# A change to a kernel

A Trainium2 kernel in raw Bass. Each change is traced through the code before it is run; then its result is given, and at the end why.

## The inputs

The reference program's inputs, by name, type and shape:

~~~text
x: float32 [6250, 256]
src: int32 [100000]
dst: int32 [100000]
edge_attr_3: float32 [100000, 3]
L0_gnn_W: float32 [256, 256]
L0_gnn_a_src: float32 [8, 32]
L0_gnn_a_dst: float32 [8, 32]
L0_gnn_edge_W: float32 [256, 3]
L0_gnn_edge_b: float32 [256]
L0_gnn_bias: float32 [256]
L0_mix_w_norm1: float32 [256]
L0_mix_w_qkv: float32 [256, 768]
L0_mix_w_out: float32 [256, 256]
L0_mix_b_out: float32 [256]
L0_mix_w_norm2: float32 [256]
L0_ffn_Wg: float32 [8, 256]
L0_ffn_bg: float32 [8]
L0_ffn_W1: float32 [8, 1024, 256]
L0_ffn_b1: float32 [8, 1024]
L0_ffn_W2: float32 [8, 256, 1024]
L0_ffn_b2: float32 [8, 256]
~~~

## The kernel

This version passes the check below. Parts that the changes do not touch are left out, as marked.

~~~python
from contextlib import ExitStack
import numpy as np
import concourse.bass as bass
from concourse import mybir
ALU = mybir.AluOpType
ACT = mybir.ActivationFunctionType
AX = mybir.AxisListType
F32 = mybir.dt.float32
BF16 = mybir.dt.bfloat16
I32 = mybir.dt.int32
P = 128
D = 256
KC = D // P
HEADS = 8
HD = D // HEADS
N = 6250
NT = 50
NP = NT * P
LAST = N // P
# ... lines 20 to 27 left out
NS = 440
SG = 4
QUAD = 4
TILES = 2 * QUAD
NQ = NS // QUAD
NG = ET // TILES
# ... lines 34 to 37 left out
SUM_BANKS = 8
# ... lines 39 to 42 left out
LN_EPS = 1e-5
# ... lines 44 to 47 left out
RL = RC * P
# ... lines 49 to 58 left out
        self.home, self.at = home, 0
    def take(self, words, dtype=F32):
        lo, self.at = self.at, self.at + words
# ... lines 62 to 80 left out
    def sem(name):
        made.append(ctx.enter_context(nc.semaphore(name)))
        return made[-1]
# ... lines 84 to 115 left out
def pipeline(eng, n, stages, unroll=2, straight=0):
    stages = [(*stage, n)[:3] for stage in stages]
    far, near = (pick(lag for lag, _, _ in stages) for pick in (max, min))
    def turn(T, r, j):
        for lag, fn, tiles in stages:
            t = T - lag if isinstance(T, int) else T + (r - lag)
            if not isinstance(T, int) or 0 <= t < tiles:
                fn(t, (r - lag) % unroll, j + (r - lag) // unroll)
    first = -(-max(far + 4, straight) // unroll) * unroll
    end = min(tiles + min(lag, 0) for lag, _, tiles in stages) // unroll * unroll
    if straight:
        first = min(first, end)
# ... lines 128 to 135 left out
def moments(V, done, stats, mean, half, var):
    m0, m1, v0, v1 = (stats[:, :, j] for j in (1, 4, 2, 5))
    V.tensor_tensor(mean[:], m0, m1, ALU.add)
    V.tensor_tensor(half[:], m0, m1, ALU.subtract)
    done(V.tensor_tensor(var[:], v0, v1, ALU.add))
    V.tensor_scalar(mean[:], mean[:], 0.5, None, ALU.mult)
    done(V.tensor_scalar(half[:], half[:], 0.5, None, ALU.mult))
    done(V.tensor_tensor(half[:], half[:], half[:], ALU.mult))
    done(V.scalar_tensor_tensor(out=var[:], in0=var[:], scalar=1.0 / D, in1=half[:], op0=ALU.mult, op1=ALU.add))
def front(nc, c, io, wall, ms, r1, x_all, hrows, htab, xTtab, xntab, wparts, src, dst_i, attr, first_node, steps,
          block_row, tile_row, dst_in, attr_in, spare, dl, keys):
    with ExitStack() as ctx:
        sb = lambda name, shape, dt=F32: ctx.enter_context(nc.sbuf_tensor(name, shape, dt))
        sem = semaphores(nc, ctx)
        R = 4
        B = NT - 1
# ... lines 152 to 159 left out
        stats = pieces.take(NT * 6).rearrange("p (t n) -> p t n", n=6)
        mean, rstd, half, var = (pieces.take(NT) for _ in range(4))
# ... lines 162 to 183 left out
        var_ready, rstd_ready, ms_ready, r1_ready = sem("var_ready"), sem("rstd_ready"), sem("ms_ready"), sem("r1_ready")
# ... lines 185 to 191 left out
        by_head = lambda ap: ap.rearrange("p (h d) -> p h d", h=HEADS)
# ... lines 193 to 253 left out
        def _(pool):
            G = nc.gpsimd
# ... lines 256 to 260 left out
            G.tensor_scalar(middle, middle, -0.5, None, ALU.add).then_inc(middle_ready, 1)
            pool.wait_ge(var_ready, 1)
            G.tensor_tensor(rstd, half, c.minus_half[:].broadcast_to([P, NT]), ALU.pow).then_inc(rstd_ready, 1)
            pool.wait_ge(ms_ready, 1)
            G.tensor_tensor(r1[:], ms[:], c.minus_half[:].broadcast_to([P, NT]), ALU.pow).then_inc(r1_ready, 1)
# ... lines 266 to 276 left out
        def _(dve):
            V, step = nc.vector, Steps()
            def done(ins):
                ins.then_inc(plan_step, 1)
                dve.wait_ge(plan_step, step.last())
# ... lines 282 to 291 left out
            V.tensor_tensor(ew_parts[:, 2, :], ew_rest, ew_parts[:, 1, :], ALU.subtract).then_inc(ew_ready, 1)
# ... lines 293 to 305 left out
            V.tensor_scalar(half, var, LN_EPS, None, ALU.add).then_inc(var_ready, 1)
# ... lines 307 to 341 left out
            every = lambda ap: ap[:, 0:B].unsqueeze(1).broadcast_to([P, SG, B])
# ... lines 343 to 365 left out
            def normalise(t, s, i):
                if again(t, R):
                    dve.wait_ge(xT_made, t - R + 1)
                    dve.wait_ge(xn_out[s], 16 * i)
                V.tensor_scalar(xn[:, s, :], x_all[:, bass.ds(t, 1)].rearrange("p o n -> p (o n)"),
                                mean[:, bass.ds(t, 1)], rstd[:, bass.ds(t, 1)], ALU.subtract, ALU.mult
                                ).then_inc(xn_ready, 1)
            def keep_rows_here(t, s, i):
                dve.wait_ge(proj_made, t + 1)
                dve.wait_ge(hrow_ready, t + 1)
                V.tensor_copy(rows_of(t), by_head(h_ps[s])[:, :, 0:HW]).then_inc(rows_ready, 1)
# ... lines 377 to 421 left out
        def _(act):
# ... lines 423 to 436 left out
            def copy_h(t, s, i):
# ... lines 438 to 440 left out
                nc.scalar.copy(by_head(hrow[:, s, :]), by_head(h_ps[s])[:, :, 1:HW + 1]).then_inc(hrow_ready, 1)
# ... lines 442 to 447 left out
def keep_rows(nc, act, g, first, mtab, msg, alpha, rows_in, rows_out, collected):
# ... lines 449 to 451 left out
    nc.scalar.copy(alpha[:, (AHEAD + g * TILES) * HEADS:(AHEAD + (g + 1) * TILES) * HEADS].rearrange(
                       "p (k h) -> p k h", k=TILES),
                   msg[:, s, :, :].rearrange("p k (h d) -> p k h d", h=HEADS)[:, :, :, HD]).then_inc(collected, 1)
def project_dense(nc, c, r1, wall, xTtab, qtab, htab, mtab, src, alpha, spare, msg, dst_i, attr, first_node, dl,
                  attr_parts, dlrows, keytab, block_row, bank_plan):
    with ExitStack() as ctx:
        sb = lambda name, shape, dt=F32: ctx.enter_context(nc.sbuf_tensor(name, shape, dt))
        sem = semaphores(nc, ctx)
# ... lines 460 to 466 left out
        scale = sb("scale", [P, 2])
        proj_made, neg_ready, v_ready, exp_ready, qk_ready = (
            sem("proj2_made"), sem("neg_ready"), sem("v_ready"), sem("exp_ready"), sem("qk_ready"))
# ... lines 470 to 475 left out
        after = sb("after", [P, SG])
# ... lines 477 to 482 left out
        ranks = used.take(NS + 1, I32)[0:1]
# ... lines 484 to 493 left out
        def _(sp):
# ... lines 495 to 515 left out
            sp.dma_start(keytab[0:1].rearrange("(o n) -> o n", o=1), c.minus_half[0:1, :]).then_inc(stored, 16)
# ... lines 517 to 533 left out
        def _(dve):
            V, step = nc.vector, Steps()
            def done(ins):
                ins.then_inc(plan_step, 1)
                dve.wait_ge(plan_step, step.last())
            V.memset(v[:, :, :, P:P + 1], 1.0).then_inc(one_ready, 1)
            def negative_part(t, s, i):
                if again(t, 2):
                    dve.wait_ge(exp_ready, t - 1)
                    dve.wait_ge(qk_ready, t - 1)
                V.tensor_copy(scale[:, s % 2:s % 2 + 1], r1[:, bass.ds(t, 1)]).then_inc(scale_ready, 1)
                dve.wait_ge(proj_made, t + 1)
                V.tensor_scalar(neg[:, s % 2, :], qk_ps[s % 2][:], 0.0, None, ALU.min).then_inc(neg_ready, 1)
            def feature_map(t, s, i):
                dve.wait_ge(exp_ready, t + 1)
# ... lines 549 to 590 left out
        def _(pe):
            def project(t, s, i):
                pe.wait_ge(xT_in[s], 16 * (i + 1))
                if again(t, 2):
                    pe.wait_ge(exp_ready, t - 1)
# ... lines 596 to 600 left out
            def sum_kv(t, s, i):
                first, last = (t == 0, t == LAST) if isinstance(t, int) else (False, False)
# ... lines 603 to 613 left out
            pe.wait_ge(exp_ready, NT)
# ... lines 615 to 619 left out
        def _(act):
            def evacuate(t, s, i):
# ... lines 622 to 625 left out
                nc.scalar.activation(v[:, s, :, 0:P], v_ps[s % 2].rearrange("p (c n) -> p c n", c=KC), ACT.Copy,
                                     scale=scale[:, s % 2:s % 2 + 1]).then_inc(v_ready, 1)
# ... lines 628 to 631 left out
                nc.scalar.activation(neg[:, s % 2, :], neg[:, s % 2, :], ACT.Exp, scale=scale[:, s % 2:s % 2 + 1]
                                     ).then_inc(exp_ready, 1)
# ... lines 634 to 640 left out
def mix_weights(nc, c, w_out, mix, ksum):
    with ExitStack() as ctx:
        sb = lambda name, shape, dt=F32: ctx.enter_context(nc.sbuf_tensor(name, shape, dt))
        sem = semaphores(nc, ctx)
        wo, kv, kvT, diag = sb("wo", [P, KC, D]), sb("kv", [P, KC, P]), sb("kvT", [P, KC, P]), sb("diag", [P, KC, P])
        sums = sb("k_sums", [P, KC])
# ... lines 647 to 658 left out
        def _(dve):
            nc.vector.memset(kv[:], 0.0).then_inc(kv_zero, 1)
            nc.vector.tensor_copy(sums[:], kv_ps[:, :, P]).then_inc(sums_ready, 1)
            dve.wait_ge(kv_zero, 1)
            for hd in range(HEADS):
                rows = slice(HD * hd % P, HD * hd % P + HD)
                nc.vector.tensor_copy(kv[rows, HD * hd // P, rows], kv_ps[rows, HD * hd // P, rows]).then_inc(kv_ready, 1)
# ... lines 666 to 689 left out
    _, blocks = nc.values_load_multi_w_load_instructions(block_row[0:1, bass.ds(q * QUAD, QUAD)], engines=[eng],
                                                         min_val=0, max_val=NT - 1,
                                                         skip_runtime_bounds_check_because=PLANNED)
    return blocks
def load_tiles(nc, eng, tile_row, q):
    _, tiles = nc.values_load_multi_w_load_instructions(tile_row[0:1, bass.ds(q * QUAD, QUAD)], engines=[eng],
# ... lines 696 to 700 left out
def spread_turns():
    turns = []
    for q in range(NQ):
        turn = max(q + 1, keep_turn(min(q, NG - 1)))
# ... lines 705 to 709 left out
def plan_banks(V, done, block_row, rows, ranks, plan):
    block, new, keep, before, rank, home = (rows[0:1, n, :] for n in range(6))
# ... lines 712 to 728 left out
        done(V.scalar_tensor_tensor(out=out, in0=keep, scalar=-float(SUM_BANKS), in1=home, op0=ALU.mult, op1=ALU.add))
def load_plan(nc, eng, plan, j, q, most):
    _, values = nc.values_load_multi_w_load_instructions(plan[0:1, j, bass.ds(q * QUAD, QUAD)], engines=[eng],
                                                         min_val=0, max_val=most,
                                                         skip_runtime_bounds_check_because=PLANNED)
# ... lines 734 to 740 left out
def score_edges_and_mix(nc, c, wparts, hrows, htab, mtab, attr_parts, dlrows, src, block_row, tile_row, alpha, s_src, msg, mix,
                        ksum, b_out, qtab, xntab, ytab, ss, keytab, key_rows, cuttab, cut_rows, cut, cuts_within):
    with ExitStack() as ctx:
        sb = lambda name, shape, dt=F32: ctx.enter_context(nc.sbuf_tensor(name, shape, dt))
        sem = semaphores(nc, ctx)
# ... lines 746 to 768 left out
        den, z = sb("den", [P, HEADS]), sb("z", [P, HEADS])
# ... lines 770 to 787 left out
        def _(sp):
# ... lines 789 to 808 left out
            def store_h(t, s, i):
                sp.wait_ge(h_ready, t + 1)
                sp.dma_start(ytab[bass.ds(t * P, P), :], h[:, s, :]).then_inc(h_out[s], 16)
# ... lines 812 to 817 left out
            for s in range(2):
                sp.wait_ge(h_out[s], 16 * len(range(s, NN, 2)))
# ... lines 820 to 878 left out
        def _(act):
            def distances(q):
# ... lines 881 to 883 left out
                nc.scalar.activation(away[:], dl_all[:, q % R, :], ACT.Abs, bias=minus_lane[:]).then_inc(away_ready, 1)
            def matches(q):
# ... lines 886 to 888 left out
                nc.scalar.activation(onehotT[:, q % 2, :, :].rearrange("p k e -> p (k e)"), away[:], ACT.Relu,
                                     bias=c.ones[:, 0:1], scale=-1.0).then_inc(onehotT_ready, 1)
# ... lines 891 to 917 left out
            def spread_s_src(T, s, i):
                for q in range(NQ):
                    if turns[q] == T:
                        tiles = load_tiles(nc, mybir.EngineType.Activation, tile_row, q)
# ... lines 922 to 926 left out
                        for k in range(QUAD):
                            nc.scalar.copy(s_src[:, q % SPREAD, 2 * k:2 * k + 2, :].rearrange("p e h -> p (e h)"),
                                           alpha[:, bass.ds((tiles[k] + AHEAD) * HEADS, 2 * HEADS)]).then_inc(spread, 1)
# ... lines 930 to 953 left out
        def _(dve):
# ... lines 955 to 976 left out
            def close(T, s, i):
                for q in range(NQ):
                    if turns[q] + 2 == T:
# ... lines 980 to 982 left out
                        mine = alpha[:, q * TILES * HEADS:(q + 1) * TILES * HEADS].rearrange("p (k h) -> p k h", k=TILES)
# ... lines 984 to 987 left out
            def normalise_q(t, s, i):
# ... lines 989 to 991 left out
                V.tensor_reduce(den[:], heads(qprod[:]), AX.X, ALU.add).then_inc(q_step, 1)
                dve.wait_ge(q_step, 4 * t + 2)
                V.tensor_scalar(den[:], den[:], ATT_EPS, None, ALU.add).then_inc(q_step, 1)
                dve.wait_ge(q_step, 4 * t + 3)
                V.reciprocal(z[:], den[:]).then_inc(q_step, 1)
# ... lines 997 to 999 left out
                V.tensor_tensor(heads(qz[:, s, :]), heads(q2[:, s, :]),
                                z[:].unsqueeze(2).broadcast_to([P, HEADS, HD]), ALU.mult).then_inc(qz_ready, 1)
# ... lines 1002 to 1020 left out
def softmax_numerators(nc, c, cut, cuts_within, alpha, a, most, ss):
    with ExitStack() as ctx:
        sb = lambda name, shape, dt=F32: ctx.enter_context(nc.sbuf_tensor(name, shape, dt))
        sem = semaphores(nc, ctx)
        top = sb("top", [P, RL])
# ... lines 1026 to 1032 left out
        below_ready, back, exp_ready, ms_ready = sem("below_ready"), sem("turned_back"), sem("num_exp_ready"), sem("ms2_ready")
# ... lines 1034 to 1043 left out
        def _(pe):
            for n, (g0, w) in enumerate(groups):
# ... lines 1046 to 1048 left out
                for t in range(w):
                    last = nc.tensor.transpose(c.ps[n % 4][:, t * P:(t + 1) * P], top[:, (g0 + t) * P:(g0 + t + 1) * P],
# ... lines 1051 to 1056 left out
            for d in range(2):
                pe.wait_ge(ends_ready, d + 1)
                lo = d * P
                nc.tensor.transpose(row_ps[0:1, lo:lo + P], (top[:, RL - 1:RL], most[:, 0:1])[d], c.ident[:]
# ... lines 1061 to 1064 left out
            for n, (g0, w) in enumerate(groups):
                pe.wait_ge(below_ready, n + 1)
                if n >= 4:
                    pe.wait_ge(exp_ready, n - 3)
# ... lines 1069 to 1073 left out
        def _(act):
            def order(n):
                g0, w = groups[n]
                nc.scalar.copy(top[:, g0 * P:(g0 + w) * P].rearrange("p (t h g) -> p t h g", t=w, g=RANGES),
# ... lines 1078 to 1085 left out
            for n, (g0, w) in enumerate(groups):
                act.wait_ge(back, n + 1)
                nc.scalar.activation(by_range[:, g0:g0 + w],
                                     c.ps[n % 4][:, 0:w * P].rearrange("p (t h g) -> p t h g", t=w, g=RANGES),
                                     ACT.Exp, scale=-1.0).then_inc(exp_ready, 1)
        @block.vector
        def _(dve):
            V, step = nc.vector, Steps()
            def done(ins):
                ins.then_inc(step_sem, 1)
                dve.wait_ge(step_sem, step.last())
# ... lines 1097 to 1099 left out
            for n, (g0, w) in enumerate(groups):
                lo, hi = g0 * P, (g0 + w) * P
                dve.wait_ge(copied, n + 1)
                done(V.tensor_tensor_scan(top[:, lo:hi], cut[:, lo:hi], a[:, lo:hi], -FAR if n == 0 else top[:, lo - 1:lo],
# ... lines 1104 to 1112 left out
            done(V.tensor_tensor_scan(top[:], cut[:, 0:RL], a, carry[:, 0:1], ALU.add, ALU.max))
            backward = cut[:, RL:0:-1], top[:, ::-1]
# ... lines 1115 to 1123 left out
            for g0, w in groups:
                part = slice(g0 * P, (g0 + w) * P)
                V.tensor_tensor(a[:, part], most[:, part], a[:, part], ALU.subtract).then_inc(below_ready, 1)
NN = NT - 1
def sum_messages(nc, c, mtab, tile_row, dl, bank_plan, alpha, acc, x, bias, w_norm2, r2, ytab):
    with ExitStack() as ctx:
        sb = lambda name, shape, dt=F32: ctx.enter_context(nc.sbuf_tensor(name, shape, dt))
        sem = semaphores(nc, ctx)
# ... lines 1132 to 1151 left out
        NM = 2 * NN
        @block.sync
        def _(sp):
            sp.dma_start(plan[:], bank_plan).then_inc(plan_in, 16)
            for j, row in enumerate((bias, w_norm2)):
                sp.dma_start(rows_sb[:, j, :], row.rearrange("(o d) -> o d", o=1).broadcast_to([P, D])
                             ).then_inc(setup_in, 16)
            def load_rows(q, s, i):
                tiles = load_tiles(nc, mybir.EngineType.SP, tile_row, q)
                if again(q, R):
                    sp.wait_ge(sums_made, QUAD * (q - R + 1))
                for k in range(QUAD):
                    sp.dma_start(msg[:, s, 2 * k:2 * k + 2, :], mtab[:, bass.ds(tiles[k], 2), :]).then_inc(rows_in[s], 16)
            def load_hx(t, s, i):
                if again(t, 2):
                    sp.wait_ge(y_ready, t - 1)
                for buf, table in ((h, ytab), (x2, x)):
                    sp.dma_start(buf[:, s, :], table[bass.ds(t * P, P), :]).then_inc(hx_in[s], 16)
            def store(t, s, i):
                sp.wait_ge(y_ready, t + 1)
                sp.dma_start(ytab[bass.ds(t * P, P), :], y[:, s, :]).then_inc(y_out[s], 16)
            pipeline(sp, NQ, [(0, load_rows), (0, mix_tile(load_hx), NM), (4, mix_tile(store), NM)], R)
            for s in range(2):
                sp.wait_ge(y_out[s], 16 * len(range(s, NN, 2)))
        @block.gpsimd
        def _(pool):
# ... lines 1178 to 1181 left out
            pipeline(pool, NN, [(0, add_bias)])
        @block.vector
        def _(dve):
            V = nc.vector
            V.memset(blank[:], 0.0).then_inc(zeroed, 1)
            V.memset(acc[:, :, 0:HX], 0.0).then_inc(zeroed, 1)
            def onehots(q, s, i):
                if again(q, R):
                    dve.wait_ge(sums_made, QUAD * (q - R + 1))
                V.tensor_tensor(onehot[:, s, :, :], c.lane16[:].unsqueeze(1).broadcast_to([P, TILES, P]),
                                dl[:, bass.ds(q * QUAD, QUAD), :].rearrange("p n e -> p (n e)").unsqueeze(2).broadcast_to(
                                    [P, TILES, P]), ALU.is_equal).then_inc(onehot_ready, 1)
            def weigh(q, s, i):
                dve.wait_ge(rows_in[s], QUAD * 16 * (i + 1))
                for k in range(2):
                    m = msg[:, s, 4 * k:4 * k + 4, :].rearrange("p e (h d) -> p e h d", h=HEADS)[:, :, :, 0:HD]
                    w = alpha[:, bass.ds((2 * q + k) * 4 * HEADS, 4 * HEADS)].rearrange("p (e h) -> p e h", e=4)
                    V.tensor_tensor(m, m, w.unsqueeze(3).broadcast_to([P, 4, HEADS, HD]), ALU.mult
# ... lines 1200 to 1219 left out
        def _(pe):
# ... lines 1221 to 1223 left out
            def reduce(q, s, i):
                mine = load_plan(nc, mybir.EngineType.PE, plan, 0, q, SUM_BANKS - 1)
                ahead = [(mine[0] + k) & (SUM_BANKS - 1) for k in range(1, QUAD + 1)]
# ... lines 1227 to 1232 left out
                for k in range(QUAD):
# ... lines 1234 to 1236 left out
                    for e in range(2):
                        last = nc.tensor.matmul(bank(mine[k]), onehot[:, s, 2 * k + e, :],
# ... lines 1239 to 1247 left out
        def _(act):
            def copy_weights(q, s, i):
                act.wait_ge(rows_in[s], QUAD * 16 * (i + 1))
                nc.scalar.copy(msg[:, s, :, :].rearrange("p k (h d) -> p k h d", h=HEADS)[:, :, :, HD], alpha[:, bass.ds(q * TILES * HEADS, TILES * HEADS)].rearrange(
                    "p (k h) -> p k h", k=TILES)).then_inc(weights_ready, 1)
            def place(u, b, blk):
                nc.scalar.copy(acc[:, bass.ds(blk, 1), 0:HX].rearrange("p o n -> p (o n)"), bank(b)
                               ).then_inc(placed, 1)
            def place_last(q, s, i):
                full = load_plan(nc, mybir.EngineType.Activation, plan, 2, q, SUM_BANKS - 1)
                blk = load_plan(nc, mybir.EngineType.Activation, plan, 3, q, NT - 1)
                for k in range(QUAD):
# ... lines 1260 to 1263 left out
                    place(u, full[k], blk[k])
# ... lines 1265 to 1270 left out
            act.wait_ge(sums_made, NS)
            act.wait_ge(placed, NS)
            place(NS, b, blk)
EXPERTS = 8
HIDDEN = 1024
HIC = HIDDEN // P
TOPK = 2
MT = (TOPK * N + EXPERTS * (P - 1)) // P
# ... lines 1279 to 1289 stand in the diff
        sem = semaphores(nc, ctx)
        gw, gb = sb("gw", [P, KC, EXPERTS]), sb("gb", [P, EXPERTS])
        late = EXPERTS - 2
        y = w2[:, late:, :, :].rearrange("p e c n -> p (e c n)")[:, 0:2 * PART * D].rearrange(
            "p (s t d) -> p s t d", s=2, t=PART)
        shared = sb("shared7", [P, PART, D])
        den, rec = sb("den7", [P, PART, HEADS]), sb("rec7", [P, PART, HEADS])
# ... lines 1297 to 1302 stand in the diff
        atf = sb("atf", [P, TOPK, PART])
        gap, one_plus = sb("gap", [P, PART]), sb("one_plus", [P, PART])
        probs = sb("probs", [P, TOPK, PART])
        expert_id, real = sb("expert_id", [P, EXPERTS]), sb("real", [P, 1])
        chosen, weighed = (sb(n, [P, TOPK, PART, EXPERTS]) for n in ("chosen", "weighed"))
        both16, before16 = sb("both16", [P, 2, PART * EXPERTS], BF16), sb("before16", [P, P], BF16)
        ones16 = sb("ones16", [P, P], BF16)
        part_sum, so_far = sb("part_sum", [P, EXPERTS]), sb("so_far", [P, EXPERTS])
        so_far16 = sb("so_far16", [P, 2, EXPERTS], BF16)
        region = sb("region", [P, EXPERTS])
        place, slot_f = sb("place", [P, PART, EXPERTS]), sb("slot_f", [P, TOPK, PART])
        slots = sb("slots", [P, PARTS, TOPK, PART], I32)
# ... lines 1315 to 1318 left out
        passed = shared[0:1, :, :].rearrange("p t d -> p (t d)")[:, 0:MT * EXPERTS].rearrange(
            "p (t e) -> p t e", e=EXPERTS)
        consts_in, numbered, iota_ready = sem("gate_in"), sem("nodes_numbered"), sem("route_iota")
        y_in, x1_out = [sem(f"y7_in{s}") for s in range(2)], [sem(f"x1_out{s}") for s in range(2)]
        pad_out, step_sem, x1_ready = sem("pad_out"), sem("finish_step"), sem("x1_ready")
        var_ready, rstd_ready, normed = sem("var7_ready"), sem("rstd7_ready"), sem("normed")
        turned, nT_ready, gate_made = sem("nT_made"), sem("nT_ready"), sem("gate_made")
        scores_ready, gap_ready, exp_ready = sem("scores_ready"), sem("gap_ready"), sem("exp8_ready")
        both_ready, ranked, slots_ready, ends_ready = (
            sem("both_ready"), sem("ranked"), sem("slots_ready"), sem("ends_ready"))
        counted, total_made = sem("counted8"), sem("total_made")
        scattered, = gather_semaphores(c, 1)
        block = ctx.enter_context(nc.Block())
        nT_ps = [c.ps[b] for b in range(4)]
# ... lines 1333 to 1351 stand in the diff
            load(1)
            sp.dma_start(out[NN * P:NP, :], c.zeros[:]).then_inc(pad_out, 16)
# ... lines 1354 to 1360 stand in the diff
                    sp.dma_start(w1[:, e], w1t[e].rearrange("(c p) n -> p c n", p=P)).then_inc(w1_in, 16)
                    if e < late:
                        sp.dma_start(w2[:, e], w2t[e].rearrange("(c p) n -> p c n", p=P)).then_inc(w2_in, 16)
            sp.wait_ge(normed, NN)
            for s in range(2):
                sp.wait_ge(x1_out[s], 16 * len(range(s, PARTS, 2)))
            for e in range(late, EXPERTS):
                sp.dma_start(w2[:, e], w2t[e].rearrange("(c p) n -> p c n", p=P)).then_inc(w2_in, 16)
# ... lines 1369 to 1374 left out
        def _(pool):
            G = nc.gpsimd
            G.iota(acc[:, 0:NN, XW - 1], [[P, NN]], base=0, channel_multiplier=1,
                   allow_small_or_imprecise_dtypes=True).then_inc(numbered, 1)
            G.iota(expert_id[:], [[1, EXPERTS]], base=0, channel_multiplier=0, allow_small_or_imprecise_dtypes=True)
            G.iota(region[:], [[CAP, EXPERTS]], base=0, channel_multiplier=0, allow_small_or_imprecise_dtypes=True)
            G.iota(real[:], [[0, 1]], base=0, channel_multiplier=1, allow_small_or_imprecise_dtypes=True)
            G.iota(tile_id[:], [[1, MT]], base=0, channel_multiplier=0, allow_small_or_imprecise_dtypes=True)
            G.memset(ones16[:], 1.0).then_inc(iota_ready, 1)
            pool.wait_ge(iota_ready, 1)
            G.affine_select(out=before16[:], in_=ones16[:], compare_op=ALU.is_gt, fill=0.0, base=0,
                            pattern=[[1, P]], channel_multiplier=-1).then_inc(iota_ready, 1)
            pool.wait_ge(numbered, 1)
# ... lines 1388 to 1426 stand in the diff
            pe.wait_ge(iota_ready, 2)
            def turn(m):
# ... lines 1429 to 1436 stand in the diff
                        last = nc.tensor.transpose(nT_ps[m % 4][:, lo:lo + P], acc[:, t, j * P:(j + 1) * P], c.ident[:])
                last.then_inc(turned, 1)
            def gate(m):
                n, first = pairs[m]
# ... lines 1441 to 1447 stand in the diff
                                                gw[:, j, :], start=(j == 0), stop=(j == KC - 1))
                last.then_inc(gate_made, 1)
            def rank(n):
# ... lines 1451 to 1474 stand in the diff
                             ).then_inc(total_made, 1)
        @block.vector
        def _(dve):
            V, step = nc.vector, Steps()
            def done(ins):
# ... lines 1480 to 1561 stand in the diff
            done(V.tensor_copy(end_row[:], ntiles[:]))
            dve.sem_inc(ends_ready, 1)
            done(V.tensor_scalar(count[:], count[:], P - 1.0, None, ALU.add))
            done(V.tensor_copy(ntiles_i[:], count[:]))
            done(V.tensor_single_scalar(ntiles_i[:], ntiles_i[:], 7, ALU.arith_shift_right))
            done(V.tensor_copy(ntiles[:], ntiles_i[:]))
            done(V.tensor_tensor_scan(tend[:], ntiles[:], zero[:, 0:EXPERTS], 0.0, ALU.add, ALU.add))
            done(V.tensor_tensor(tstart[:], tend[:], ntiles[:], ALU.subtract))
            done(V.scalar_tensor_tensor(out=first_row[:], in0=tstart[:], scalar=-float(P), in1=region[0:1, :],
                                        op0=ALU.mult, op1=ALU.add))
            V.tensor_copy(step_row[:, 0:1], first_row[:, 0:1])
            done(V.tensor_tensor(step_row[:, 1:], first_row[:, 1:], first_row[:, 0:EXPERTS - 1], ALU.subtract))
            over = lambda ap: ap.unsqueeze(1).broadcast_to([1, MT, EXPERTS])
            done(V.tensor_tensor(passed, over(tstart[:]), tile_id[:].unsqueeze(2).broadcast_to([1, MT, EXPERTS]),
                                 ALU.is_le))
            done(V.tensor_reduce(expert_f[:], passed, AX.X, ALU.add))
# ... lines 1578 to 1580 left out
            done(V.tensor_reduce(expert_f[:], passed, AX.X, ALU.add))
# ... lines 1582 to 1588 left out
def run_experts(nc, c, xs, out, space, w1, w1_in, w2, w2_in, b1t, b2, expert_row, row_of_tile):
    with ExitStack() as ctx:
        sb = lambda name, shape, dt=F32: ctx.enter_context(nc.sbuf_tensor(name, shape, dt))
        sem = semaphores(nc, ctx)
# ... lines 1593 to 1612 left out
        def _(sp):
            sp.dma_start(bias1[:], b1t).then_inc(bias_in, 16)
            sp.dma_start(bias2.rearrange("p e d -> p (e d)"),
                         b2.rearrange("e d -> (e d)").rearrange("(o n) -> o n", o=1).broadcast_to([P, EXPERTS * D])
# ... lines 1617 to 1725 left out
def build(nc, io):
    with ExitStack() as ctx:
        sb = lambda name, shape, dt=F32: ctx.enter_context(nc.sbuf_tensor(name, shape, dt))
        dram = lambda name, shape, dt=F32: nc.dram_tensor(name, shape, dt, kind="Internal").ap()
# ... lines 1730 to 1736 left out
        c.minus_half = sb("minus_half", [P, 1])
# ... lines 1738 to 1743 left out
        ytab = dram("ytab", [NP, D])
# ... lines 1745 to 1759 left out
        acc = big[:, 0:acc_words].rearrange("p (t n) -> p t n", t=NT)[:, :, 0:XW]
# ... lines 1761 to 1767 left out
        with ExitStack() as edge_ctx:
            sb = lambda name, shape, dt=F32: edge_ctx.enter_context(nc.sbuf_tensor(name, shape, dt))
            wparts = sb("wparts", [P, D], BF16)
            with ExitStack() as dense_ctx:
# ... lines 1772 to 1776 left out
                with nc.sbuf_tensor("x_all", [P, NT, D], F32) as x_all:
                    front(nc, c, io, wall, ms, r1, x_all, hrows, htab, xTtab, xntab, wparts, src, dst_i, attr,
                          first_node, steps, block_row, tile_row, dst_in, attr_in, alpha, dl, cut_words)
                with nc.sbuf_tensor("msg0", [P, RING, TILES, HX], F32) as msg:
                    project_dense(nc, c, r1, wall, xTtab, qtab, htab, mtab, src, alpha, cut_words, msg, dst_i, attr, first_node,
                                  dl, attr_parts, dlrows, keytab, block_row, bank_plan)
            ss, cuts_within = sb("ss", [P, NN]), sb("cuts_within", [P, 1])
            with ExitStack() as gather_ctx:
                gb = lambda name, shape: gather_ctx.enter_context(nc.sbuf_tensor(name, shape, F32))
                msg = gb("msg", [P, RING, TILES, HX])
                mix, ksum = gb("mix", [P, KC, D]), gb("ksum", [P, D])
# ... lines 1788 to 1792 left out
        with (nc.sbuf_tensor("w2", [P, EXPERTS, HIC, D], F32) as w2, nc.semaphore("w1_in") as w1_in,
              nc.semaphore("w2_in") as w2_in, nc.sbuf_tensor("expert_row", [1, MT], I32) as expert_row,
              nc.sbuf_tensor("row_of_tile", [1, MT], I32) as row_of_tile):
# ... lines 1796 to 1836 left out
~~~

## The check

Each version is built for the chip and then run in the instruction-level simulator with its race detector on. The run must end, and the outputs must be finite and agree with the reference within bounds. A version can fail by a data race, a semaphore race, a deadlock, NaN or inf, wrong values, a read of memory that it has not written, or a refusal by the build. The simulator fills memory that was never written with NaN and refuses most reads of bytes that still belong to an earlier tile.

## Change 1, to the kernel above

~~~diff
--- before.py
+++ after.py
@@ -1279,11 +1279,13 @@
 XW = D + EXPERTS + 1
 AW = XW + 1
 assert N + P <= NP
-PART = 7
-PARTS = NN // PART
+SIZES = (3, 6, 8, 8, 8, 8, 8)
+FIRST = (0, 3, 9, 17, 25, 33, 41, 49)
+PART = max(SIZES)
+PARTS = len(SIZES)
 CAP = NT * P
 NO_TILE = EXPERTS * CAP
-assert PARTS * PART == NN
+assert FIRST == tuple(sum(SIZES[:n]) for n in range(PARTS + 1)) and FIRST[-1] == NN
 def finish_and_route(nc, c, acc, ytab, out, gate_w, gate_b, w1t, w1, w1_in, w2t, w2, w2_in, xs, expert_row, row_of_tile):
     with ExitStack() as ctx:
         sb = lambda name, shape, dt=F32: ctx.enter_context(nc.sbuf_tensor(name, shape, dt))
@@ -1297,6 +1299,7 @@
         stats = sb("stats7", [P, PART, 6])
         half, var = sb("half7", [P, PART]), sb("var7", [P, PART])
         eps_var, mean, rstd = sb("eps_var7", [P, 2, PART]), sb("mean7", [P, 2, PART]), sb("rstd7", [P, 2, PART])
+        offsets, offset_ready = sb("offsets", [P, 2, PART]), sem("offset_ready")
         nT = sb("nT", [P, 2, 2 * D])
         scores = sb("scores", [P, PART, EXPERTS])
         top, at = sb("top8", [P, PART, 8]), sb("at8", [P, PART, 8], mybir.dt.uint32)
@@ -1333,19 +1336,19 @@
         gate_ps = [c.ps[b][:, 0:PART * EXPERTS] for b in (4, 5)]
         place_ps = [c.ps[b][:, 0:PART * EXPERTS] for b in (6, 7)]
         total_ps = c.ps[4][:, 0:EXPERTS]
-        tiles = lambda n: slice(n * PART, (n + 1) * PART)
+        tiles = lambda n: slice(FIRST[n], FIRST[n + 1])
         by_head = acc[:, 0:NN, 0:HX].rearrange("p t (h d) -> p t h d", h=HEADS)
-        table = lambda ap, n: ap[n * PART * P:(n + 1) * PART * P, :].rearrange("(t p) d -> p t d", p=P)
+        table = lambda ap, n: ap[FIRST[n] * P:FIRST[n + 1] * P, :].rearrange("(t p) d -> p t d", p=P)
         by_expert = lambda ap: ap.rearrange("p (t e) -> p t e", e=EXPERTS)
-        pairs = [(n, i) for n in range(PARTS) for i in range(0, PART, 2)]
-        first_pair = lambda n: n * (len(pairs) // PARTS)
+        pairs = [(n, i) for n in range(PARTS) for i in range(0, SIZES[n], 2)]
+        first_pair = lambda n: sum(1 for m, _ in pairs if m < n)
         @block.sync
         def _(sp):
             def load(n):
                 if n >= 2:
-                    sp.wait_ge(normed, PART * (n - 1))
+                    sp.wait_ge(normed, FIRST[n - 1])
                     sp.wait_ge(x1_out[n % 2], 16 * (n // 2))
-                sp.dma_start(y[:, n % 2, :, :], table(ytab, n)).then_inc(y_in[n % 2], 16)
+                sp.dma_start(y[:, n % 2, 0:SIZES[n], :], table(ytab, n)).then_inc(y_in[n % 2], 16)
             load(0)
             sp.dma_start(gw[:], gate_w.rearrange("(c p) n -> p c n", p=P)).then_inc(consts_in, 16)
             sp.dma_start(gb[:], gate_b.rearrange("(o d) -> o d", o=1).broadcast_to([P, EXPERTS])).then_inc(consts_in, 16)
@@ -1354,7 +1357,7 @@
             sp.dma_start(xs[NO_TILE:NO_TILE + P, :], c.no_node[:]).then_inc(pad_out, 16)
             for n in range(PARTS):
                 sp.wait_ge(x1_ready, n + 1)
-                sp.dma_start(table(out, n), y[:, n % 2, :, :]).then_inc(x1_out[n % 2], 16)
+                sp.dma_start(table(out, n), y[:, n % 2, 0:SIZES[n], :]).then_inc(x1_out[n % 2], 16)
                 if n + 2 < PARTS:
                     load(n + 2)
                 for e in range(EXPERTS * n // PARTS, EXPERTS * (n + 1) // PARTS):
@@ -1388,39 +1391,45 @@
             def root(n):
                 pool.wait_ge(var_ready, n + 1)
                 if n >= 2:
-                    pool.wait_ge(normed, PART * (n - 1))
-                G.tensor_tensor(rstd[:, n % 2, :], eps_var[:, n % 2, :], c.minus_half[:].broadcast_to([P, PART]), ALU.pow
+                    pool.wait_ge(normed, FIRST[n - 1])
+                w = SIZES[n]
+                G.tensor_tensor(rstd[:, n % 2, 0:w], eps_var[:, n % 2, 0:w], c.minus_half[:].broadcast_to([P, w]), ALU.pow
                                 ).then_inc(rstd_ready, 1)
-            for n in range(min(3, PARTS)):
-                root(n)
+            root(0)
+            root(1)
             for n in range(PARTS):
                 pool.wait_ge(slots_ready, n + 1)
-                for k in range(PART):
-                    t = n * PART + k
+                for k in range(SIZES[n]):
+                    t = FIRST[n] + k
                     rows = P if t < LAST else LAST_ROWS
                     for j in range(TOPK):
                         G.indirect_dma_start(xs, bass.IndirectOffsetOnAxis(ap=slots[0:rows, n, j, k:k + 1], axis=0),
                                              acc[0:rows, t, :], None).then_inc(scattered, 16)
-                if n + 3 < PARTS:
-                    root(n + 3)
+                if n + 2 < PARTS:
+                    root(n + 2)
             pool.wait_ge(scattered, 16 * TOPK * NN)
         @block.scalar
         def _(act):
+            def normalise(n):
+                act.wait_ge(offset_ready, n + 1)
+                for k in range(SIZES[n]):
+                    nc.scalar.activation(acc[:, FIRST[n] + k, 0:D], y[:, n % 2, k, :], ACT.Identity,
+                                         bias=offsets[:, n % 2, k:k + 1], scale=rstd[:, n % 2, k:k + 1]
+                                         ).then_inc(normed, 1)
             def copy_nT(n):
                 for m in range(first_pair(n), first_pair(n + 1)):
-                    width = min(2, PART - pairs[m][1]) * D
+                    width = min(2, SIZES[n] - pairs[m][1]) * D
                     act.wait_ge(turned, m + 1)
                     if m >= 2:
                         act.wait_ge(gate_made, m - 1)
                     nc.scalar.copy(nT[:, m % 2, 0:width], nT_ps[m % 4][:, 0:width]).then_inc(nT_ready, 1)
             def exponent(n):
                 act.wait_ge(gap_ready, n + 1)
-                nc.scalar.activation(gap[:], gap[:], ACT.Exp).then_inc(exp_ready, 1)
-            for n in range(PARTS + 1):
-                if n < PARTS:
-                    copy_nT(n)
-                if n >= 1:
-                    exponent(n - 1)
+                nc.scalar.activation(gap[:, 0:SIZES[n]], gap[:, 0:SIZES[n]], ACT.Exp).then_inc(exp_ready, 1)
+            for n in range(PARTS):
+                normalise(n)
+                copy_nT(n)
+                exponent(n)
         @block.tensor
         def _(pe):
             pe.wait_ge(consts_in, 32)
@@ -1429,8 +1438,8 @@
                 n, first = pairs[m]
                 if m >= 4:
                     pe.wait_ge(nT_ready, m - 3)
-                for k in range(first, min(first + 2, PART)):
-                    t = n * PART + k
+                for k in range(first, min(first + 2, SIZES[n])):
+                    t = FIRST[n] + k
                     pe.wait_ge(normed, t + 1)
                     for j in range(KC):
                         lo = (k - first) * D + j * P
@@ -1441,7 +1450,7 @@
                 pe.wait_ge(nT_ready, m + 1)
                 if first == 0 and n >= 2:
                     pe.wait_ge(scores_ready, n - 1)
-                for k in range(first, min(first + 2, PART)):
+                for k in range(first, min(first + 2, SIZES[n])):
                     for j in range(KC):
                         lo = (k - first) * D + j * P
                         last = nc.tensor.matmul(gate_ps[n % 2][:, k * EXPERTS:(k + 1) * EXPERTS], nT[:, m % 2, lo:lo + P],
@@ -1451,24 +1460,23 @@
                 pe.wait_ge(both_ready, n + 1)
                 if n >= 2:
                     pe.wait_ge(slots_ready, n - 1)
-                mine = both16[:, n % 2, :]
-                out_ps = place_ps[n % 2]
+                w = SIZES[n]
+                mine = both16[:, n % 2, 0:w * EXPERTS]
+                out_ps = place_ps[n % 2][:, 0:w * EXPERTS]
                 nc.tensor.matmul(out_ps, before16[:], mine, start=True, stop=False, skip_group_check=True)
-                for k in range(1, PART):
-                    nc.tensor.matmul(out_ps[:, k * EXPERTS:], ones16[:], mine[:, 0:(PART - k) * EXPERTS],
+                for k in range(1, w):
+                    nc.tensor.matmul(out_ps[:, k * EXPERTS:], ones16[:], mine[:, 0:(w - k) * EXPERTS],
                                      start=False, stop=False, skip_group_check=True)
                 nc.tensor.matmul(by_expert(out_ps), ones16[:],
-                                 so_far16[:, n % 2, :].unsqueeze(1).broadcast_to([P, PART, EXPERTS]),
+                                 so_far16[:, n % 2, :].unsqueeze(1).broadcast_to([P, w, EXPERTS]),
                                  start=False, stop=True, skip_group_check=True).then_inc(ranked, 1)
-            for n in range(PARTS + 1):
-                if n < PARTS:
-                    for m in range(first_pair(n), first_pair(n + 1) + 1):
-                        if m < first_pair(n + 1):
-                            turn(m)
-                        if m > first_pair(n):
-                            gate(m - 1)
-                if n >= 1:
-                    rank(n - 1)
+            for n in range(PARTS):
+                for m in range(first_pair(n), first_pair(n + 1) + 1):
+                    if m < first_pair(n + 1):
+                        turn(m)
+                    if m > first_pair(n):
+                        gate(m - 1)
+                rank(n)
             pe.wait_ge(scores_ready, PARTS)
             pe.wait_ge(counted, PARTS)
             nc.tensor.matmul(total_ps, ones16[:], so_far16[:, PARTS % 2, :], start=True, stop=True
@@ -1480,82 +1488,88 @@
                 ins.then_inc(step_sem, 1)
                 dve.wait_ge(step_sem, step.last())
             def add_up(n):
-                sums = by_head[:, tiles(n), :, :]
-                done(V.tensor_scalar(den[:], sums[:, :, :, HD], 1e-10, None, ALU.max))
-                done(V.reciprocal(rec[:], den[:]))
-                done(V.tensor_tensor(shared[:].rearrange("p t (h d) -> p t h d", h=HEADS), sums[:, :, :, 0:HD],
-                                     rec[:].unsqueeze(3).broadcast_to([P, PART, HEADS, HD]), ALU.mult))
+                w = SIZES[n]
+                sums, mine = by_head[:, tiles(n), :, :], y[:, n % 2, 0:w, :]
+                done(V.tensor_scalar(den[:, 0:w], sums[:, :, :, HD], 1e-10, None, ALU.max))
+                done(V.reciprocal(rec[:, 0:w], den[:, 0:w]))
+                done(V.tensor_tensor(shared[:, 0:w, :].rearrange("p t (h d) -> p t h d", h=HEADS), sums[:, :, :, 0:HD],
+                                     rec[:, 0:w].unsqueeze(3).broadcast_to([P, w, HEADS, HD]), ALU.mult))
                 dve.wait_ge(y_in[n % 2], 16 * (n // 2 + 1))
-                V.tensor_tensor(y[:, n % 2, :, :], y[:, n % 2, :, :], shared[:], ALU.add).then_inc(x1_ready, 1)
+                V.tensor_tensor(mine, mine, shared[:, 0:w, :], ALU.add).then_inc(x1_ready, 1)
                 dve.wait_ge(x1_ready, n + 1)
-                for k in range(PART):
+                for k in range(w):
                     last = V.bn_stats(stats[:, k, :], y[:, n % 2, k, :])
                 done(last)
-                moments(V, done, stats, mean[:, n % 2, :], half, var)
-                V.tensor_scalar(eps_var[:, n % 2, :], var[:], LN_EPS, None, ALU.add).then_inc(var_ready, 1)
-            def normalise(n):
+                moments(V, done, stats[:, 0:w], mean[:, n % 2, 0:w], half[:, 0:w], var[:, 0:w])
+                V.tensor_scalar(eps_var[:, n % 2, 0:w], var[:, 0:w], LN_EPS, None, ALU.add).then_inc(var_ready, 1)
+            def offset(n):
+                w = SIZES[n]
                 dve.wait_ge(rstd_ready, n + 1)
-                for k in range(PART):
-                    V.tensor_scalar(acc[:, n * PART + k, 0:D], y[:, n % 2, k, :], mean[:, n % 2, k:k + 1],
-                                    rstd[:, n % 2, k:k + 1], ALU.subtract, ALU.mult).then_inc(normed, 1)
+                V.scalar_tensor_tensor(out=offsets[:, n % 2, 0:w], in0=mean[:, n % 2, 0:w], scalar=-1.0,
+                                       in1=rstd[:, n % 2, 0:w], op0=ALU.mult, op1=ALU.mult).then_inc(offset_ready, 1)
             def choose(n):
-                both = by_expert(both16[:, n % 2, :])
+                w = SIZES[n]
+                both = by_expert(both16[:, n % 2, 0:w * EXPERTS])
+                mine, ranks = scores[:, 0:w, :], place[:, 0:w, :]
+                every = lambda ap: ap.unsqueeze(1).broadcast_to([P, w, EXPERTS])
+                each = lambda ap: ap.unsqueeze(2).broadcast_to([P, w, EXPERTS])
                 dve.wait_ge(gate_made, first_pair(n + 1))
-                V.tensor_tensor(scores[:], by_expert(gate_ps[n % 2]), gb[:].unsqueeze(1).broadcast_to([P, PART, EXPERTS]),
-                                ALU.add).then_inc(scores_ready, 1)
+                V.tensor_tensor(mine, by_expert(gate_ps[n % 2][:, 0:w * EXPERTS]), every(gb[:]), ALU.add
+                                ).then_inc(scores_ready, 1)
                 dve.wait_ge(scores_ready, n + 1)
-                for k in range(PART):
+                for k in range(w):
                     last = V.max(top[:, k, :], scores[:, k, :])
                 done(last)
-                for k in range(PART):
+                for k in range(w):
                     last = V.max_index(at[:, k, :], top[:, k, :], scores[:, k, :])
-                V.tensor_tensor(gap[:], top[:, :, 1], top[:, :, 0], ALU.subtract).then_inc(gap_ready, 1)
+                V.tensor_tensor(gap[:, 0:w], top[:, 0:w, 1], top[:, 0:w, 0], ALU.subtract).then_inc(gap_ready, 1)
                 done(last)
-                done(V.tensor_copy(atf[:], at[:, :, 0:TOPK].rearrange("p t j -> p j t")))
+                done(V.tensor_copy(atf[:, :, 0:w], at[:, 0:w, 0:TOPK].rearrange("p t j -> p j t")))
                 for j in range(TOPK):
-                    last = V.tensor_tensor(chosen[:, j, :, :], expert_id[:].unsqueeze(1).broadcast_to([P, PART, EXPERTS]),
-                                           atf[:, j, :].unsqueeze(2).broadcast_to([P, PART, EXPERTS]), ALU.is_equal)
+                    last = V.tensor_tensor(chosen[:, j, 0:w, :], every(expert_id[:]), each(atf[:, j, 0:w]), ALU.is_equal)
                 done(last)
                 if n >= 1:
                     dve.wait_ge(ranked, n)
-                done(V.tensor_tensor(both, chosen[:, 0, :, :], chosen[:, 1, :, :], ALU.add))
+                done(V.tensor_tensor(both, chosen[:, 0, 0:w, :], chosen[:, 1, 0:w, :], ALU.add))
                 if n == PARTS - 1:
-                    done(V.tensor_scalar(both[:, PART - 1, :], both[:, PART - 1, :], real[:], None, ALU.mult))
+                    done(V.tensor_scalar(both[:, w - 1, :], both[:, w - 1, :], real[:], None, ALU.mult))
                 dve.sem_inc(both_ready, 1)
                 done(V.tensor_reduce(part_sum[:], both.rearrange("p t e -> p e t"), AX.X, ALU.add))
                 done(V.tensor_tensor(so_far[:], so_far[:], part_sum[:], ALU.add))
                 V.tensor_copy(so_far16[:, (n + 1) % 2, :], so_far[:]).then_inc(counted, 1)
                 dve.wait_ge(exp_ready, n + 1)
-                done(V.tensor_scalar(one_plus[:], gap[:], 1.0, None, ALU.add))
-                done(V.reciprocal(probs[:, 0, :], one_plus[:]))
-                done(V.tensor_tensor(probs[:, 1, :], probs[:, 0, :], gap[:], ALU.mult))
+                done(V.tensor_scalar(one_plus[:, 0:w], gap[:, 0:w], 1.0, None, ALU.add))
+                done(V.reciprocal(probs[:, 0, 0:w], one_plus[:, 0:w]))
+                done(V.tensor_tensor(probs[:, 1, 0:w], probs[:, 0, 0:w], gap[:, 0:w], ALU.mult))
                 for j in range(TOPK):
-                    last = V.tensor_tensor(weighed[:, j, :, :], chosen[:, j, :, :],
-                                           probs[:, j, :].unsqueeze(2).broadcast_to([P, PART, EXPERTS]), ALU.mult)
+                    last = V.tensor_tensor(weighed[:, j, 0:w, :], chosen[:, j, 0:w, :], each(probs[:, j, 0:w]), ALU.mult)
                 done(last)
-                done(V.tensor_tensor(acc[:, tiles(n), D:D + EXPERTS], weighed[:, 0, :, :], weighed[:, 1, :, :], ALU.add))
+                done(V.tensor_tensor(acc[:, tiles(n), D:D + EXPERTS], weighed[:, 0, 0:w, :], weighed[:, 1, 0:w, :], ALU.add))
                 dve.wait_ge(ranked, n + 1)
-                done(V.tensor_tensor(place[:], by_expert(place_ps[n % 2]),
-                                     region[:].unsqueeze(1).broadcast_to([P, PART, EXPERTS]), ALU.add))
+                done(V.tensor_tensor(ranks, by_expert(place_ps[n % 2][:, 0:w * EXPERTS]), every(region[:]), ALU.add))
                 for j in range(TOPK):
-                    last = V.tensor_tensor(weighed[:, j, :, :], chosen[:, j, :, :], place[:], ALU.mult)
+                    last = V.tensor_tensor(weighed[:, j, 0:w, :], chosen[:, j, 0:w, :], ranks, ALU.mult)
                 done(last)
                 for j in range(TOPK):
-                    last = V.tensor_reduce(slot_f[:, j, :], weighed[:, j, :, :], AX.X, ALU.add)
+                    last = V.tensor_reduce(slot_f[:, j, 0:w], weighed[:, j, 0:w, :], AX.X, ALU.add)
                 done(last)
-                V.tensor_copy(slots[:, n, :, :], slot_f[:]).then_inc(slots_ready, 1)
+                V.tensor_copy(slots[:, n, :, 0:w], slot_f[:, :, 0:w]).then_inc(slots_ready, 1)
             V.memset(so_far[:], 0.0)
             V.memset(so_far16[:], 0.0)
             done(V.memset(zero[:], 0.0))
             dve.wait_ge(iota_ready, 2)
             done(V.tensor_scalar(real[:], real[:], float(LAST_ROWS), None, ALU.is_lt))
-            for n in range(PARTS + 2):
-                if n < PARTS:
-                    add_up(n)
-                if 1 <= n <= PARTS:
-                    normalise(n - 1)
-                if n >= 2:
-                    choose(n - 2)
+            add_up(0)
+            add_up(1)
+            offset(0)
+            offset(1)
+            for n in range(PARTS - 1):
+                choose(n)
+                if n >= 1:
+                    offset(n + 1)
+                if n + 2 < PARTS:
+                    add_up(n + 2)
+            choose(PARTS - 1)
             dve.wait_ge(total_made, 1)
             done(V.tensor_copy(count[:], total_ps[0:1, :]))
             done(V.tensor_tensor(ntiles[:], count[:], region[0:1, :], ALU.add))
~~~

### Trace

1. The hunks in order.
 - Constants: SIZES, FIRST, PART = 8, PARTS = 7; every buffer sized by PART grows.
 - Buffer `offsets` [P, 2, 8] and semaphore `offset_ready` are new.
 - `tiles`, `table`, `pairs`, `first_pair`, `load` and the `out` store use FIRST and SIZES.
 - Pool: `root` is sliced; two roots come first, then `root(n + 2)`, formerly three and `n + 3`.
 - ACT: new `normalise` writes `acc` and increments `normed`; order is normalise, copy_nT, exponent.
 - PE: `turn`, `gate` and `rank` are sliced; `rank(n)` now follows its own part.
 - DVE: `add_up` and `choose` are sliced, `offset` replaces `normalise`, and the order is new.

2. Do the sizes add up? 3+6+5·8 = 49 = NN, and FIRST is the prefix list 0,3,9,17,25,33,41,49, so both asserts hold. `pairs` gives 2+3+4·5 = 25, and `first_pair` gives 0,2,5,9,13,17,21,25. Part 0 has pairs (0,0) and (0,2); the second has `min(2, 3 - 2) * D` = 256 columns, and `turn`, `copy_nT` and `gate` all cut at SIZES[n]. No unwritten PSUM column is copied.

3. Does `y` still fit its alias? `w2[:, late:]` holds 2·8·256 = 4096 words; the slice takes 2·8·256 = 4096, an exact fit. `passed` needs MT·8 = 105·8 = 840 words out of `shared`'s 2048. `gate_ps` and `place_ps` use 64 columns of a bank. All inside bounds.

4. Is `y` reused too early? `load(2)` waits `normed` ≥ FIRST[1] = 3 and `x1_out[0]` ≥ 16; part 0 is tiles 0..2. `load(3)` waits 9 and `x1_out[1]` ≥ 16. `load(6)` waits FIRST[5] = 33 and 48, covering parts 0..4. The DVE readers of `y` (`bn_stats`) precede `var_ready`, `rstd_ready`, `offset_ready` and so `normed`. The late `w2` loads wait `normed` 49 and both `x1_out` counts. Each slot has one load in flight, so `y_in` has no mixed count.

5. Who orders ACT's operands? `act.wait_ge(offset_ready, n + 1)` follows a DVE instruction issued after `dve.wait_ge(rstd_ready, n + 1)`, so Pool's `rstd` is complete. The summed `y` is complete by `dve.wait_ge(x1_ready, n + 1)`. ACT overwrites `acc[:, t, 0:D]`, from which `add_up` read `sums`; those reads ended with `done` before `var_ready`. Closed.

6. Can `offsets`, `rstd`, `mean` or `eps_var` be overwritten while in use? `offset(2)` writes slot 0; its wait `rstd_ready` ≥ 3 comes from `root(2)`, which waited `normed` ≥ 3, so ACT finished part 0. `root(3)` waits 9 before slot 1 of `rstd`; this also implies that `offset(1)` had finished reading it. `mean` slot 0 is rewritten by `add_up(2)`, after `choose(0)` waited `gate_made`, which rests on `normed` and `offset_ready`. `eps_var` slot 0 was read by `root(0)`, awaited in `offset(0)`. For a middle trip, `add_up(5)` follows `choose(3)` and `offset(4)`; slot 1 was last used by part 3, which `choose(3)` closes.

7. Is there a cycle? DVE runs add_up 0, 1, offset 0, 1, choose 0, add_up 2, choose 1, offset 2, add_up 3, choose 2, offset 3, and so on, ending choose 5, offset 6, choose 6.
 - First trips: `add_up(1)` needs `load(1)`, issued before any `x1_ready` wait. ACT normalises part 0, copies pairs 0 and 1, then `exponent(0)` needs `gap_ready` 1, incremented inside `choose(0)` before its `exp_ready` wait. PE finishes pairs 0 and 1, then `rank(0)` needs `both_ready` 1, incremented before DVE waits `ranked` 1. `choose(0)` ends.
 - `add_up(2)` needs `load(2)`, hence `normed` 3, already there.
 - `add_up(3)` needs `load(3)`, hence `normed` 9: `offset(1)` was early and `exponent(0)` is past.

8. Pool in the same trace: after `slots_ready` 1 it scatters part 0 and runs `root(2)`, waiting `var_ready` 3 from `add_up(2)`, which needs nothing from Pool. `offset(2)` comes after `choose(1)`. Middle: `root(4)` after `slots_ready` 3 needs `add_up(4)`, issued just after `choose(2)`. Last: `root(6)` after `slots_ready` 5 needs `add_up(6)`, issued at n = 4; `offset(6)` follows `choose(5)`. `add_up(6)` needs `load(6)`, `normed` 33 = parts 0..4, and `choose(4)` has already required them. No cycle.

9. PE and ACT among themselves: copy of pair m waits `gate_made` ≥ m-1, and PE issues `gate(m-2)` before `turn(m)`. `turn(m)` waits `nT_ready` ≥ m-3, freeing the bank of pair m-4. At a part border, part 2 starts at m = 5: nT_ready ≥ 2 holds. `gate` of part 2 waits `scores_ready` 1 before gate bank 4. `rank(2)` waits `slots_ready` 1 before place bank 6. DVE reads banks 4 to 7, and ACT's read bank is one of 0..3.

10. Is the scattered row complete? The DMA reads `acc[0:rows, t, :]`, columns 0..255 of which ACT now writes. Pool waits only `slots_ready`, but DVE passed `gate_made` ≥ `first_pair(n + 1)`, and PE's turns of that part waited `normed` ≥ t+1. The chain holds, and the D:D+8 columns are closed by `done`. Closed for tile 48 as well: its normed wait is 49.

11. Accumulation in `rank`: `start=True` covers w·8 columns, the shifted products cover k·8 to w·8, and the last covers all. For part 0, w = 3, the widths are 24, 16, 8 and 24. The gate groups use j = 0 start, then j = 1 on the same columns with nothing between, so clearing the bank's bits harms no open group. `so_far16[:, n % 2]` was written by `choose(n-1)`, before the dones that precede `both_ready` n+1. Its rewrite waits `ranked` n.

12. Is any cell past w read? `den`, `rec`, `stats`, `gap`, `one_plus`, `probs`, `atf`, `chosen`, `weighed`, `slot_f` and `slots` are all cut 0:w in both writer and reader, and the Pool loop runs k < SIZES[n]. The mask for the partial tile hits `both[:, w - 1, :]` with n = 6, w = 8, that is tile 41+7 = 48 = LAST. Correct.

13. Values and legality: Identity computes y·rstd + (−mean·rstd), equal to (y−mean)·rstd up to rounding. The Trainium skill page on ScalarE allows scale and bias as per-partition [128,1] pointers and applies them as one fused multiply-add. `scalar_tensor_tensor` has SBUF fp32 operands over all 128 partitions. A rounding difference could flip a near tie in the top two, which is improbable. `broadcast_to([P, w])` matches the slices.

14. Space: growth is `shared` 1024 bytes, `offsets` 64, and the rest about 600, so near 1.7 KiB. `w2` is 64 KiB, but `w1`, `big` and the constants are allocated in left-out lines; the total cannot be formed. One semaphore is added, and their total is also unseen.

15. Weighing: no unordered access, cycle or uncovered slice emerged. The riskiest new access is ACT's write of `acc` against the Pool scatter, closed by `pe.wait_ge(normed, t + 1)` through `gate_made` and `slots_ready`. What remains is unseen space and a rounding flip in routing. The forecast is that the version passes.

Verdict before the run: it passes the check (chance of passing: 84 in 100).

### Result

The version passed the check. It also gave the right result on a Trainium2 chip.

## Why change 1 passed

A near version read memory that it had not written, or went out of bounds:

~~~text
RuntimeError: Attempt to read data for sbuf tensor gap (id: 104) accessed memory that's potentially conflicting with
  - xn2 (line 744, 
~~~

From that version to this one (the hunks that bear on the fault; 6 others are left out):

~~~diff
--- before.py
+++ after.py
@@ -1421,10 +1426,9 @@
             def exponent(n):
                 act.wait_ge(gap_ready, n + 1)
-                nc.scalar.activation(gap[:], gap[:], ACT.Exp).then_inc(exp_ready, 1)
-            for n in range(PARTS + 1):
-                if n < PARTS:
-                    copy_nT(n)
-                if n >= 1:
-                    exponent(n - 1)
+                nc.scalar.activation(gap[:, 0:SIZES[n]], gap[:, 0:SIZES[n]], ACT.Exp).then_inc(exp_ready, 1)
+            for n in range(PARTS):
+                normalise(n)
+                copy_nT(n)
+                exponent(n)
         @block.tensor
         def _(pe):
~~~

It could most easily have broken in part 0. `SIZES[0]` is 3 while `gap` is `sb("gap", [P, PART])` with `PART = 8`, and DVE writes only `gap[:, 0:w]`. Columns 3 to 7 have no writer in `choose(0)`. ACT keeps to the written columns through `nc.scalar.activation(gap[:, 0:SIZES[n]], gap[:, 0:SIZES[n]], ACT.Exp)`, and the later reads of `gap` in `choose`, such as the one in `V.tensor_scalar(one_plus[:, 0:w], gap[:, 0:w], 1.0, None, ALU.add)`, are cut the same way.

The near version still had `gap[:], gap[:]` in `exponent`. With the sizes of this version, its first call would read eight columns with three written. The message names `gap` and bytes that may conflict with `xn2`, an earlier tensor, which fits those five columns. The near version differs in six other hunks too; they are not printed, and are left out as not bearing on the fault.

The rule comes from the check and the message: most reads of bytes that still belong to an earlier tile are refused, this one included. The old kernel was safe with `gap[:]` because every part was `PART` wide and DVE wrote all of `gap`.

The new order also holds: `act.wait_ge(offset_ready, n + 1)` stands before ACT's reads, and `load` and `root` wait on `normed` at `FIRST[n - 1]`. The version also gave the right result on the chip; the near version on a chip is not run.

The trace in hindsight. The forecast was right. Step 12 decided it, naming `gap` among the buffers "cut 0:w in both writer and reader"; it gave that one no trip of its own.

Step 8 is false in "which needs nothing from Pool": `add_up(2)` needs `load(2)`, which waits for `normed` 3, and that rests on Pool's `root(0)`. No cycle follows, since `root(0)` precedes the loop. It is also loose in "issued just after `choose(2)`": `offset(3)` stands between, and it needs `root(3)`, which Pool runs after `slots_ready` 2, so no cycle follows there either.

Step 11 is false in "Its rewrite waits `ranked` n": `so_far16[:, n % 2]` is rewritten in `choose(n+1)`, which waits for `ranked` n+1, and that count shows that `rank(n)` has read it. The code has the right wait.

Step 14 is false in "about 600, so near 1.7 KiB": the remaining printed buffers grow by 496 bytes, so 1024 + 64 + 496 = 1584 bytes, about 1.55 KiB. That step's total and semaphore count rested on left-out lines; the pass settles that both fit. The pass also settles the doubt of step 13 about a routing flip for the tested inputs.

To carry over. When equal parts become parts of unequal width over buffers sized for the largest, check each access on every engine, one-line activations included, against the width written for the smallest first part.
